# A change to a kernel

A Trainium2 kernel in Tile. Each change is traced through the code before it is run; then its result is given, and at the end why.

## The inputs

From the reference program:

~~~python
kernel_name = 'mk_macaron_d4_jaxref_r8_82cc13'
~~~

The reference program's inputs, by name, type and shape:

~~~text
L0_attn_x: float32 [2, 512, 256]
L0_attn_q_w: float32 [256, 256]
L0_attn_k_w: float32 [256, 256]
L0_attn_v_w: float32 [256, 256]
L0_attn_g_w: float32 [256, 256]
L0_attn_out_w: float32 [256, 256]
L0_attn_fc1_w: float32 [256, 1024]
L0_attn_fc1_b: float32 [1024]
L0_attn_fc2_w: float32 [1024, 256]
L0_attn_fc2_b: float32 [256]
L0_attn_retn_norm_w: float32 [256]
L0_attn_final_norm_w: float32 [256]
L0_ffn_wg_router: float32 [32, 256]
L0_ffn_w_gate: float32 [32, 256, 176]
L0_ffn_w_up: float32 [32, 256, 176]
L0_ffn_w_down: float32 [32, 176, 256]
L0_ffn_ws_gate: float32 [256, 352]
L0_ffn_ws_up: float32 [256, 352]
L0_ffn_ws_down: float32 [352, 256]
L1_attn_Wq: float32 [256, 256]
L1_attn_bq: float32 [256]
L1_attn_Wk: float32 [256, 256]
L1_attn_bk: float32 [256]
L1_attn_Wv: float32 [256, 256]
L1_attn_bv: float32 [256]
L1_attn_Wo: float32 [256, 256]
L1_attn_bo: float32 [256]
L1_attn_Wi: float32 [256, 1]
L1_attn_bi: float32 [1]
L1_ffn_weight: float32 [256, 256]
L1_ffn_bias: float32 [256]
L2_attn_W_in: float32 [256, 1288]
L2_attn_conv_w: float32 [768, 4]
L2_attn_conv_b: float32 [768]
L2_attn_dt_bias: float32 [8]
L2_attn_A_log: float32 [8]
L2_attn_D_param: float32 [8]
L2_attn_norm_w: float32 [512]
L2_attn_W_out: float32 [512, 256]
L2_ffn_wg: float32 [256, 8]
L2_ffn_W: float32 [8, 256, 256]
L2_ffn_b: float32 [8, 256]
L3_attn_in_proj_w: float32 [256, 8512]
L3_attn_conv_w: float32 [4352, 4]
L3_attn_conv_b: float32 [4352]
L3_attn_dt_bias: float32 [64]
L3_attn_A_log: float32 [64]
L3_attn_D_param: float32 [64]
L3_attn_norm_w: float32 [4096]
L3_attn_out_proj_w: float32 [4096, 256]
L3_ffn_gate_w: float32 [8, 256]
L3_ffn_w1: float32 [8, 256, 176]
L3_ffn_w2: float32 [8, 176, 256]
L3_ffn_w3: float32 [8, 256, 176]
L3_ffn_sw1: float32 [256, 176]
L3_ffn_sw2: float32 [176, 256]
L3_ffn_sw3: float32 [256, 176]
~~~

## The kernel

This version passes the check below. Parts that the changes do not touch are left out, as marked.

~~~python
from contextlib import ExitStack, contextmanager, nullcontext
from functools import partial
from itertools import groupby
import numpy as np
import concourse.bass as bass
import concourse.tile as tile
from concourse import mybir
F32 = mybir.dt.float32
AF = mybir.ActivationFunctionType
ALU = mybir.AluOpType
AX = mybir.AxisListType
I32 = mybir.dt.int32
PSUM = bass.MemoryType.PSUM
DRAM = bass.MemoryType.DRAM
P = 128
# ... lines 16 to 21 left out
NH, DH = 16, 16
WCOLS = 3072
_CST = {}
def _const_array():
# ... lines 26 to 41 left out
    at, out = 0, []
    for k, v in parts.items():
# ... lines 44 to 46 left out
        out.append(v)
    return np.ascontiguousarray(np.concatenate(out, 1))
def _retention_tables():
# ... lines 50 to 59 left out
    for base in (cos, sin * sign):
        rows = [(base[:, None, :] * g[:, :, None]).reshape(S, D) for g in (qf, kf)]
        tabs.append(np.concatenate(rows, 1))
# ... lines 63 to 67 left out
        self.flats, self.at, self.made = flats, [0] * len(flats), {}
# ... lines 69 to 78 left out
class Route:
# ... lines 80 to 108 left out
    def centre(self, c):
        self.net.centre(self.xns[c], c, *self.scales.pop(c))
# ... lines 111 to 114 left out
        pt = psum.tile([P, KD, P], F32, tag="mm", name="pt_r")
# ... lines 116 to 119 left out
        ps = psum.tile([P, self.E], F32, tag="mm", name="ps_lg")
# ... lines 121 to 138 left out
class Net:
# ... lines 140 to 156 left out
        at = sum(_CST[k][1] for k in ("ident", "le"))
# ... lines 158 to 183 left out
    def in_order(self, tail, engines=("PE", "Activation", "DVE", "Pool")):
# ... lines 185 to 206 left out
    def settle(self, b, n=CB, psum=None, adder=None):
        parts = self.pending.get(b, [])
        while len(parts) > CB - n:
            parts.pop(0)(psum, adder)
        if not parts:
            self.pending.pop(b, None)
    def prepare_next(self, behind=()):
        if self.ahead:
            ahead, self.ahead = self.ahead, None
            with ExitStack() as es:
                for i in behind:
                    es.enter_context(self.tc.issue_after(i))
                ahead()
    def last_on(self, engine):
        traced = self.nc.cur_bb.bb.instructions
        return next(i for i in reversed(traced) if i.engine.name == engine)
    def transpose_tokens(self, src, dst, psum, half, k):
        ps = psum.tile([P, S], F32, tag="mm", name="ps_tr")
        for j in range(CB):
            self.nc.tensor.transpose(ps[:, j * P : (j + 1) * P], src[:, j, k * P : (k + 1) * P], self.ident)
        self.evac(dst[:, k, half * S : (half + 1) * S], ps)
    def moment(self, pool, name, c):
        st = pool.tile([P, 6], F32, name=f"ln_st{name}")
        mv = pool.tile([P, 2], F32, name=f"ln_mv{name}")
        self.nc.vector.bn_stats(st, self.x[:, c, :])
        self.nc.vector.bn_aggr(mv, st)
# ... lines 233 to 243 left out
    def moments(self, pool, b):
        nc = self.nc
        self.settle(b)
        st = pool.tile([P, CB, 6], F32, name=f"ln_st{b}")
        mv = pool.tile([P, CB, 2], F32, name=f"ln_mv{b}")
        for cc in range(CB):
            nc.vector.bn_stats(st[:, cc, :], self.x[:, b * CB + cc, :])
            nc.vector.bn_aggr(mv[:, cc, :], st[:, cc, :])
# ... lines 252 to 260 left out
        for cc in range(CB):
# ... lines 262 to 270 left out
    turned = lowered = None
# ... lines 272 to 300 left out
            ps = [psum.tile([P, S], F32, tag="mm", name="ps_tr") for _ in range(KD)]
# ... lines 302 to 318 left out
    def rms(self, pool, out, h, w):
# ... lines 320 to 322 left out
        nc.vector.tensor_reduce(r, out, AX.X, ALU.add)
# ... lines 324 to 326 left out
    def topk(self, pool, out, s, e, k, b):
# ... lines 328 to 337 left out
        nc.vector.tensor_reduce(need, out, AX.X, ALU.add)
# ... lines 339 to 345 left out
        ps = psum.tile([P, CB, e], F32, tag="mm", name="ps_lg")
# ... lines 347 to 356 left out
        ps = psum.tile([P, KD, e], F32, tag="mm", name="ps_rt")
# ... lines 358 to 375 left out
        at = [(i * bw, min((i + 1) * bw, f)) for i in range(n)]
        return [(gv[:, :, a:b], uv[:, :, a:b], dv[: b - a, i, :], b - a) for i, (a, b) in enumerate(at)]
    def shared_unit(self, work, psA, psM, xT, blocks, half, scale):
        nc = self.nc
        cols = slice(half * S, (half + 1) * S)
        acc = [psA.tile([P, 2, D], F32, tag="acc", name=f"acc{i}") for i in range(2)]
        def front(gv, uv, bw):
            pg = psM.tile([P, S], F32, tag="mm", name="pg")
            pu = psM.tile([P, S], F32, tag="mm", name="pu")
# ... lines 385 to 409 left out
        for i in range(2):
            c0 = half * CB + 2 * i
            nc.vector.tensor_tensor(self.x[:, c0 : c0 + 2, :], self.x[:, c0 : c0 + 2, :], acc[i], ALU.add)
    def comb_transposed(self, pool, psum, comb, groups):
        ct = pool.tile([8, groups, T], F32, name="combT")
        for g in range(groups):
            for half in range(B):
                ps = psum.tile([8, S], F32, tag="mm", name="ps_ct")
                for j in range(CB):
                    self.nc.tensor.transpose(
                        ps[:, j * P : (j + 1) * P], comb[:, half * CB + j, g * 8 : (g + 1) * 8], self.ident
                    )
                self.evac(ct[:, g, half * S : (half + 1) * S], ps)
        return ct
    def slots(self, sb, tp, psM, mask, e, cap, r):
# ... lines 425 to 429 left out
        pos = psM.tile([P, NC + 1, e], F32, tag="mm", name="ps_pos")
# ... lines 431 to 439 left out
        nc.vector.tensor_reduce(full, pos[:, NC, :], AX.X, ALU.max)
# ... lines 441 to 504 left out
    def experts_sparse(self, ew, ps, xes, table, rows, lists, w, ex, f, tiles, beside=(), ahead=4, wp=None):
# ... lines 506 to 510 left out
        def load(e):
            t = wp.tile([P, 2 * (KD * f + D)], F32, tag="wo", name="wo") if wp else self.w("we")
# ... lines 513 to 517 left out
            self.loaded.append(self.last_on("SP"))
# ... lines 519 to 566 left out
        def down_(n, e, js, hT, wd):
# ... lines 568 to 577 left out
            for i, j in enumerate(js):
# ... lines 579 to 588 left out
                self.puts.append(put_rows)
        units = [(e, tiles[i : i + 2]) for e in ex for i in range(0, len(tiles), 2)]
        N = len(units)
        st, held = {}, {}
        def fetch(n):
# ... lines 594 to 596 left out
            st[n] = [held[e], gather(n, e, js)]
        for n in range(min(ahead, N)):
            fetch(n)
        for n in range(N + 2):
            if n + ahead < N:
                fetch(n + ahead)
            if n < N and n != 1:
                st[n].append(turn_x(n, st[n][1], len(units[n][1])))
            if 0 <= n - 2 < N:
                st[n - 2].append(turn_h(n - 2, st[n - 2][3], len(units[n - 2][1])))
            if 0 <= n - 1 < N:
                (wgu, _), xe, xeT = st[n - 1][:3]
                e, js = units[n - 1]
                st[n - 1].append(hidden(n - 1, e, xe, xeT, wgu, len(js)))
            if n == 1 and n < N:
                st[n].append(turn_x(n, st[n][1], len(units[n][1])))
            if 0 <= n - 2 < N:
                down_(n - 2, *units[n - 2], st[n - 2][4], st[n - 2][0][1])
                del st[n - 2]
            for _ in range(min(4, len(beside))):
                beside.pop(0)()
    def moe(self, pre, names, E, F, K, FS, PER, tiles, cap, r, scores, scale):
# ... lines 619 to 622 left out
        with ExitStack() as es:
# ... lines 624 to 627 left out
            with ExitStack() as fs:
# ... lines 629 to 633 left out
                with tc.tile_pool(name="ln", bufs=1) as lp:
# ... lines 635 to 644 left out
                    with self.in_order(tail, ("PE", "Activation")):
# ... lines 646 to 652 left out
                        normed = self.last_on("Pool")
# ... lines 654 to 657 left out
                if cap < T and new:
                    zero = lists.tile([P, D], F32, name="zero")
                    nc.vector.memset(zero, 0.0)
                    with tc.issue_after(normed):
                        for c in range(NC):
                            nc.gpsimd.dma_start(route.rv[c, :, :K, :], zero.unsqueeze(1).to_broadcast([P, K, D]))
                    normed = self.last_on("Pool")
# ... lines 665 to 671 left out
                    lists, sb, lambda: psL.tile([P, S], F32, tag="mm", name="ps_sl"), hl, row, r, 0, HI, PAD
# ... lines 673 to 676 left out
                nc.vector.tensor_reduce(m, s, AX.X, ALU.add)
# ... lines 678 to 683 left out
                with tc.issue_after(tail["PE"]) if left else nullcontext():
                    for half in range(B):
                        self.shared_unit(work, psA, psM, xT, blocks, half, 0.5)
# ... lines 687 to 689 left out
            with tc.tile_pool(name="f0p", bufs=1, space=PSUM) as psE:
# ... lines 691 to 701 left out
            with tc.tile_pool(name="f0q", bufs=1, space=PSUM) as psE:
                some = nc.values_load(over[0:1, 0:1], min_val=0, max_val=1)
                wp = es.enter_context(tc.tile_pool(name="f0o", bufs=3))
                with tc.If(some > 0):
                    rest = list(range(len(tiles), -(-cap // P)))
                    where = {}
                    with tc.tile_pool(name="f0r", bufs=1) as rp:
# ... lines 709 to 749 left out
    def l0_routed(self):
        nc = self.nc
        E, K = 32, 6
        def softmax(s, m):
            mb = m.unsqueeze(2).to_broadcast([P, CB, E])
            nc.vector.tensor_reduce(m, s, AX.X, ALU.max)
            nc.vector.tensor_tensor(s, s, mb, ALU.subtract)
            nc.scalar.activation(s, s, AF.Exp)
            nc.vector.tensor_reduce(m, s, AX.X, ALU.add)
# ... lines 759 to 775 left out
    def l0_weights(self):
        with self.tc.tile_pool(name="l0keep", bufs=1) as sb:
# ... lines 778 to 789 left out
    def l0_attn(self):
        nc, tc, a = self.nc, self.tc, self.a
        pre = "L0_attn_"
        HQ = 32
        NQ = P // HQ
        NG = NH // NQ
        assert NQ == NG
        with ExitStack() as es:
# ... lines 798 to 805 left out
            half = sb.tile([P, NH], F32, name="half")
            nc.gpsimd.memset(half, -0.5)
# ... lines 808 to 814 left out
            def scales(c):
# ... lines 816 to 821 left out
                nc.gpsimd.tensor_tensor(sc[:, c, :], sc[:, c, :], half[:, :2], ALU.pow)
            ts, vas, kvs = [], [], []
            for i in range(2):
                ts.append(sb.tile([P, 2, NH, HQ], F32, name=f"t{i}"))
                nc.gpsimd.memset(ts[i], 0.0)
            for i in range(4):
                vas.append(sb.tile([P, NH, HQ], F32, name=f"va{i}"))
                nc.gpsimd.memset(vas[i], 0.0)
                nc.gpsimd.memset(vas[i][:, :, DH : DH + 1], 1.0)
            for i in range(3):
                kvs.append(sb.tile([P, NG, P], F32, name=f"kv{i}"))
# ... lines 833 to 848 left out
            def turn_h(c):
                if c >= NC:
                    return
                hn = S_[c].pop("hn")
                pt = psM.tile([P, KD, P], F32, tag="mm", name="pt_h")
# ... lines 854 to 861 left out
                pq = psM.tile([P, 2 * D], F32, tag="mm", name="pq")
# ... lines 863 to 875 left out
            def rotated(c):
                t = S_[c]["t"] = ts[c % 2]
                t1, t2 = S_[c].pop("t1"), S_[c].pop("t2")
# ... lines 879 to 884 left out
            def project_vg(c):
                hT = S_[c].pop("hT")
                pv = psM.tile([P, 2, D], F32, tag="mm", name="pv")
# ... lines 888 to 904 left out
            def sums(c):
                cc, t, va = c % CB, S_[c].pop("t"), S_[c]["va"]
# ... lines 907 to 924 left out
            def scores(c):
                s = S_[c]
                qT, kT = s["qT"], s.pop("kT")
# ... lines 928 to 933 left out
                for r in range(NQ):
# ... lines 935 to 938 left out
                    s["sT"].append(sT)
            def values(c):
                s = S_[c]
                cc, va, sT, qT = c % CB, s.pop("va"), s.pop("sT"), s.pop("qT")
# ... lines 943 to 965 left out
            def gate(c):
                s = S_[c]
                oT, sg = s.pop("oT"), s.pop("sg")
                pt = psM.tile([P, NG, P], F32, tag="mm", name="pt_o")
# ... lines 970 to 983 left out
                nc.vector.tensor_reduce(ss, sq, AX.X, ALU.add)
# ... lines 985 to 987 left out
                nc.gpsimd.tensor_tensor(ss, ss, half, ALU.pow)
# ... lines 989 to 991 left out
            def turn_back(c):
                od = S_[c].pop("od")
                pt = psM.tile([P, KD, P], F32, tag="mm", name="pt_d")
# ... lines 995 to 999 left out
            def out(c):
                odT = S_[c].pop("odT")
                pw = psM.tile([P, D], F32, tag="mm", name="pw")
# ... lines 1003 to 1014 left out
            def mlp_in(b):
                bs = slice(b * CB, (b + 1) * CB)
                nc.vector.tensor_scalar(ssq[:, bs], ssq[:, bs], 1.0 / D, EPS, ALU.mult, ALU.add)
                nc.gpsimd.tensor_tensor(ssq[:, bs], ssq[:, bs], half[:, :CB], ALU.pow)
# ... lines 1019 to 1025 left out
                    pt = psM.tile([P, CB, P], F32, tag="mm", name="pt_m")
# ... lines 1027 to 1042 left out
                    py = psS.tile([P, D], F32, tag=f"s{cc % 4}", name="py")
# ... lines 1044 to 1137 left out
    def l1_ahead(self):
# ... lines 1139 to 1146 left out
        with tc.tile_pool(name="f1p", bufs=1) as sb, tc.tile_pool(name="f1pm", bufs=2, space=PSUM) as psM:
# ... lines 1148 to 1150 left out
            nc.vector.tensor_reduce(al, w, AX.X, ALU.add, apply_absolute_value=True)
# ... lines 1152 to 1159 left out
                ps = psM.tile([P, D], F32, tag="mm", name="ps_bw")
# ... lines 1161 to 1164 left out
    def l1(self):
# ... lines 1166 to 1171 left out
        HQ = 32
        NQ = P // HQ
        GH = P // DH
        NG = NH // NQ
        with ExitStack() as es:
# ... lines 1177 to 1187 left out
            above = sb.tile([P, NC], F32, name="above")
# ... lines 1189 to 1193 left out
            for b in range(B):
                vas.append(sb.tile([P, NH, HQ], F32, name=f"va{b}"))
                kbs.append(sb.tile([P, KD, 2, P], F32, name=f"kb{b}"))
# ... lines 1197 to 1203 left out
            def sum_products(c):
                ps = pss[c] = psM.tile([P, D], F32, tag="mm", name="ps_add")
                y, js = sums.pop(c), (4, 5, 0, 1)
                for j in js:
                    nc.tensor.matmul(ps, self.ident, y[:, j], start=(j == js[0]), stop=(j == js[-1]))
            def summed(c):
                xc = self.x[:, c, :]
                nc.vector.tensor_tensor(xc, xc, pss.pop(c), ALU.add)
# ... lines 1212 to 1214 left out
            def turn_x(c):
                fx = self.centre(sb.tile([P, D], F32, tag="fxn", name="fxn", bufs=3), c, *ms.pop(c))
                pt = psM.tile([P, KD, P], F32, tag="mm", name="pt")
# ... lines 1218 to 1222 left out
            def back_products(c):
                xT = xts.pop(c)
                ps = pys[c] = psM.tile([P, D], F32, tag="mm", name="ps_y")
                for k in range(KD):
                    nc.tensor.matmul(ps, xT[:, k, :], self.bwT[:, k, :], start=(k == 0), stop=(k == KD - 1))
            def back_out(c):
                nc.vector.tensor_tensor(self.x[:, c, :], self.x[:, c, :], pys.pop(c), ALU.add)
            def measure(c):
                ms[c] = self.scale(sb, f"a_{c}", c)
            def norm(c):
                self.centre(xn[:, c, :], c, *ms.pop(c))
                pt = psM.tile([P, KD, P], F32, tag="mm", name="pt_n")
# ... lines 1235 to 1239 left out
            def importance(b):
                pb = pbs[b] = psM.tile([P, S], F32, tag="mm", name="pb")
# ... lines 1242 to 1246 left out
                nc.scalar.activation(ibs[b], pbs.pop(b), AF.Identity, bias=bi)
            def own(b):
                pi = pbs[b] = psM.tile([P, CB], F32, tag="mm", name="pi")
# ... lines 1250 to 1253 left out
            def own_out(b):
                nc.vector.tensor_copy(imp[:, b * CB : (b + 1) * CB], pbs.pop(b))
# ... lines 1256 to 1287 left out
            def cut_out(b):
                cut = cuts[b] = sb.tile([P, 1], F32, name=f"cut{b}")
                nc.vector.tensor_reduce(cut, pxs.pop(b)[:, KD, 0:CB], AX.X, ALU.add)
# ... lines 1291 to 1294 left out
                pq = psM.tile([P, S], F32, tag="mm", name="pq")
# ... lines 1296 to 1309 left out
                    pxs[b] = psM.tile([P, KD + 1, P], F32, tag="mm", name="px")
# ... lines 1311 to 1330 left out
                pk = pks[b] = psM.tile([P, KD, P], F32, tag="mm", name="pk")
# ... lines 1332 to 1340 left out
            def keys_out(b, xk):
                used, pk = useds[b], pks.pop(b)
# ... lines 1343 to 1345 left out
                for j in range(2):
                    (nc.gpsimd if b else nc.vector).tensor_scalar(
                        kbs[b][:, :, j, :], kT, self.c["own"][:, j : j + 1], None, ALU.mult
                    )
            pvs = {}
            def vals(b, xk):
                value_products(b, xk)
                vals_out(b, xk)
            def value_products(b, xk):
                pv = pvs[b] = psM.tile([P, D], F32, tag="mm", name="pv")
                for k in range(KD):
                    nc.tensor.matmul(pv, xk[:, k, :], wt[:, k, 2, :], start=(k == 0), stop=(k == KD - 1))
            def vals_out(b, xk):
                uc = sbe.tile([P, 1], F32, tag="uc", name="uc", bufs=2)
                nc.vector.tensor_scalar(uc, self.c["icol"][:, 0:1], cuts[b], None, ALU.is_lt)
                vt = sbe.tile([P, D], F32, tag="vt", name="vt", bufs=2)
                nc.vector.tensor_tensor(vt, pvs.pop(b), bv, ALU.add)
                (nc.gpsimd if b else nc.vector).tensor_scalar(
                    vas[b][:, :, 0:DH], vt.rearrange("p (h d) -> p h d", h=NH), uc, None, ALU.mult
                )
            st, po, outs = {}, {}, {}
            def products(n):
                c, m = n // 2, n % 2
                for r in range(NQ):
                    q = slice(r * HQ, (r + 1) * HQ)
                    nc.tensor.matmul(
                        score[:, r, m], qT[q, m, c * P : (c + 1) * P], kbs[c // CB][q, m], start=True, stop=True
                    )
            def lowered(n):
                c, m = n // 2, n % 2
                half = score[:, :, m]
                mh = mx[:, c, m * GH : (m + 1) * GH].rearrange("p (r j) -> p r j", j=2)
# ... lines 1378 to 1383 stand in the diff
                wt = self.w("w4")[:, : KD * 4 * D].rearrange("p (k n d) -> p k n d", k=KD, n=4)
                for n, name in enumerate(("Wq", "Wk", "Wv", "Wo")):
                    nc.sync.dma_start(wt[:, :, n, :], a[pre + name].rearrange("(k p) d -> p k d", p=P))
                turn_w8(psM, 4)
                self.warm(psM, 5)
                tail = {}
                for c in range(NC):
                    with self.in_order(tail):
                        if 0 <= c - 2 < NC:
                            back_products(c - 2)
                        if c < NC:
                            sum_products(c)
                            pair(c + 1)
                        if 0 <= c - 2 < NC:
                            back_out(c - 2)
                        if 0 <= c - 1 < NC:
                            turn_x(c - 1)
                        if 0 <= c - 3 < NC:
                            measure(c - 3)
                        if c >= 4:
                            norm(c - 4)
                        if c < NC:
                            summed(c)
                    if c == CB:
                        turns = [self.mixer_constants(p, nh, sb) for p, nh in (("L2_attn_", 8), ("L3_attn_", 64))]
                    if c == 1:
                        nc.gpsimd.tensor_copy(wib, wi.to_broadcast([P, KD, P]))
                        nc.vector.tensor_scalar(bqs, bq, DH**-0.5, None, ALU.mult)
                for b in range(B):
                    nc.gpsimd.memset(vas[b], 0.0)
# ... lines 1414 to 1421 stand in the diff
                    turn_x(7)
                    importance(0)
                    back_out(6)
                    measure(6)
                    norm(4)
                    own(0)
                    norm(5)
                    own_out(0)
                    back_products(7)
                    ranks(0, 0)
                    back_out(7)
                    measure(7)
                    for m in range(KD):
                        queries(0, m)
                    turn_w8(psM, 2)
                    norm(6)
                    ranks(0, 1)
                    norm(7)
                    ranks(0, 2)
                    ranks(0, 3)
                with self.in_order(tail, ("PE", "Activation", "DVE")):
                    importance(1)
                    places(0)
                    crowd(0, [0])
                    own(1)
                    crowd(0, [1])
                    chosen(0)
                    own_out(1)
                    cut_product(0)
                    xk = crowded(0)
                    ranks(1, 0)
                    key_products(0, xk)
                    cut_out(0)
                    value_products(0, xk)
                    turn_w8(psM)
# ... lines 1457 to 1469 stand in the diff
                    pt = psM.tile([P, NQ, P], F32, tag=f"t{i}", name=f"ps_t{i}")
                    for h in range(NQ):
                        nc.tensor.transpose(pt[:, h, :], p[:, i * NQ + h, :], self.ident)
                    pT = sb.tile([P, NQ, P], F32, tag=f"pT{i}", name=f"pT{i}", bufs=2)
                    nc.scalar.copy(pT, pt)
                    st[n].append(pT)
            def values(n):
                c, m = n // 2, n % 2
                if m == 0:
                    po[c] = psM.tile([P, NG, P], F32, tag="o", name="po")
                for i, pT in enumerate(st.pop(n)):
                    g = 2 * m + i
                    for h in range(NQ):
                        nc.tensor.matmul(
                            po[c][h * HQ : (h + 1) * HQ, g, :],
                            vas[c // CB][:, g * NQ + h, :],
                            pT[:, h, :],
                            start=(g == 0),
                            stop=True,
                            skip_group_check=True,
                        )
            oTs, pts, o2s, pws, fxs = {}, {}, {}, {}, {}
            def take_o(c):
                oTs[c] = sb.tile([P, NG, P], F32, tag="oT", name="oT", bufs=2)
                nc.scalar.copy(oTs[c], po.pop(c))
            def turn_o(c):
                oT = oTs.pop(c)
                pt = pts[c] = psM.tile([P, NG, P], F32, tag="o", name="pt_o")
                for g in range(NG):
                    nc.tensor.transpose(pt[:, g, :], oT[:, g, :], self.ident)
            def divide(c):
                p3 = pts.pop(c).rearrange("p g (h d) -> p (g h) d", d=HQ)
# ... lines 1502 to 1507 left out
                outs[c] = o.rearrange("p h d -> p (h d)")
            def turn_back(c):
                of = outs.pop(c)
                pt = psM.tile([P, KD, P], F32, tag="mm", name="pt2")
                for k in range(KD):
                    nc.tensor.transpose(pt[:, k, :], of[:, k * P : (k + 1) * P], self.ident)
                o2s[c] = sb.tile([P, KD, P], F32, tag="oT2", name="oT2", bufs=2)
                nc.scalar.copy(o2s[c], pt)
            def project(c):
                oT2 = o2s.pop(c)
                pw = pws[c] = psM.tile([P, D], F32, tag="mm", name="pw")
                for k in range(KD):
                    nc.tensor.matmul(pw, oT2[:, k, :], wt[:, k, 3, :], start=(k == 0), stop=(k == KD - 1))
            def projected(c):
                xc = self.x[:, c, :]
                nc.vector.tensor_tensor(xc, xc, pws.pop(c), ALU.add)
                front(c)
            def centre_x(c):
                fxs[c] = self.centre(sb.tile([P, D], F32, tag="fxn", name="fxn", bufs=3), c, *ms.pop(c))
                nc.gpsimd.tensor_tensor(self.x[:, c, :], self.x[:, c, :], self.hb, ALU.add)
            def turn_fx(c):
                fx = fxs.pop(c)
                pt = psM.tile([P, KD, P], F32, tag="mm", name="pt")
                for k in range(KD):
                    nc.tensor.transpose(pt[:, k, :], fx[:, k * P : (k + 1) * P], self.ident)
                xts[c] = sb.tile([P, KD, P], F32, tag="fxT", name="fxT", bufs=3)
                nc.scalar.copy(xts[c], pt)
            nth = 1
            N = 2 * NC
            xk = None
            def within(f, k):
                if k >= 0 and k % 2 == 0 and k // 2 < NC:
# ... lines 1540 to 1546 stand in the diff
                    if n == 0:
                        ranks(1, 1)
                    elif n == 1:
                        ranks(1, 2)
                        ranks(1, 3)
                    elif n == 2:
                        places(1)
                        chosen(1)
                    elif n == 3:
                        xk = crowded(1)
                        cut_out(1)
                    elif n == 5:
                        vals_out(1, xk)
                    within(projected, n - 4)
                    within(divide, n - 3)
                    if n == 4:
# ... lines 1563 to 1568 stand in the diff
                    within(take_o, n - 2)
                    within(turn_back, n - 3)
                    within(turn_fx, n - 6)
                    if n < N:
                        turn(n)
                    if n == 2:
                        crowd(1)
                        cut_product(1)
                    elif n == 4:
                        value_products(1, xk)
                    within(turn_o, n - 2)
                    within(project, n - 3)
                    within(back_products, n - 6)
                    if n + 1 < N:
                        lowered(n + 1)
                        self.lowered = self.last_on("DVE")
    def l2_turned(self):
        nc, tc, a = self.nc, self.tc, self.a
        E = 8
        pre = "L2_ffn_"
        self.l2es = ExitStack()
        keep = self.l2es.enter_context(tc.tile_pool(name="f2keep", bufs=1))
        self.w8T = keep.tile([P, KD, E, D], F32, name="w8T")
        self.b8 = keep.tile([E, D], F32, name="b8")
        self.wg8 = keep.tile([P, KD, E], F32, name="wg8")
        nc.sync.dma_start(self.wg8, a[pre + "wg"].rearrange("(k p) e -> p k e", p=P))
        nc.sync.dma_start(self.b8, a[pre + "b"])
        halves = []
        for e0 in range(0, E, 4):
            wn = self.w("w8")[:, : 4 * KD * D].rearrange("p (e c d) -> p e c d", e=4, c=KD)
            for e in range(4):
                nc.sync.dma_start(wn[:, e], a[pre + "W"][e0 + e].rearrange("(c p) d -> p c d", p=P))
            halves.append(wn)
        def turns():
            for h, wn in enumerate(halves):
                for k in range(KD):
                    for e2 in range(0, 4, 2):
                        psM, copy = yield
                        ps = psM.tile([P, 2, KD, P], F32, tag="mm", name="ps_w8")
                        for e in range(2):
                            for c in range(KD):
                                nc.tensor.transpose(
                                    ps[:, e, c, :], wn[:, e2 + e, c, k * P : (k + 1) * P], self.ident
                                )
                        copy(
                            self.w8T[:, k, 4 * h + e2 : 4 * h + e2 + 2, :].rearrange("p e d -> p (e d)"),
                            ps.rearrange("p e c d -> p (e c d)"),
                        )
            yield
        g = turns()
# ... lines 1619 to 1621 left out
    def l2_weights(self):
        with self.l2es:
            with self.tc.tile_pool(name="f2into", bufs=1) as p:
# ... lines 1625 to 1627 left out
    def l2_ffn(self):
        nc, tc = self.nc, self.tc
        E = 8
        with ExitStack() as es:
            sb = es.enter_context(tc.tile_pool(name="f2", bufs=3))
            st = es.enter_context(tc.tile_pool(name="f2s", bufs=1))
# ... lines 1634 to 1647 left out
            def next_measure(c):
                if into is not None and 0 <= c < NC:
                    nms[c] = self.scale(st, f"n{c}", c)
            def next_turn(c):
                if c not in nms:
                    return
                xn = self.centre(sb.tile([P, D], F32, tag="nxn", name="nxn"), c, *nms.pop(c))
                pt = psM.tile([P, KD, P], F32, tag="mm", name="pt_nx")
# ... lines 1656 to 1658 left out
            def measure(c):
                with tc.issue_after(self.lowered) if self.lowered else nullcontext():
                    ms[c] = self.scale(st, c, c)
            def turn(c):
                if c == NC:
                    return
                xn = self.centre(sb.tile([P, D], F32, tag="xn", name="xn"), c, *ms.pop(c))
                pt = psM.tile([P, KD, P], F32, tag="mm", name="pt")
# ... lines 1667 to 1670 left out
            def gates(c):
# ... lines 1672 to 1676 left out
                m, t, r = (st.tile([P, 1], F32, name=f"{n}{c}") for n in ("m", "t", "r"))
                lg = sb.tile([P, E], F32, tag="lg", name="lg")
                oh = sb.tile([P, E], F32, tag="oh", name="oh")
                w = ws[c] = st.tile([P, E], F32, name=f"w{c}")
                nc.vector.tensor_reduce(m, pl, AX.X, ALU.max)
                nc.vector.tensor_scalar(lg, pl, m, None, ALU.subtract)
                nc.scalar.activation(w, lg, AF.Exp)
                nc.vector.scalar_tensor_tensor(oh, lg, 0.0, self.c["desc"], ALU.is_equal, ALU.mult)
                nc.vector.tensor_reduce(t, oh, AX.X, ALU.max)
                nc.vector.tensor_scalar(oh, oh, t, 0.5, ALU.is_equal, ALU.mult)
                nc.vector.tensor_reduce(r, w, AX.X, ALU.add)
# ... lines 1688 to 1693 left out
                ps = (psY if c else psM).tile([P, 2, D], F32, tag="mm", name="ps_y")
# ... lines 1695 to 1712 left out
                pb = psM.tile([P, D], F32, tag="mm", name="pb")
# ... lines 1714 to 1727 left out
            for c in range(-1, NC):
# ... lines 1729 to 1737 left out
                with self.in_order(tail, ("PE",)):
# ... lines 1739 to 1751 left out
            with self.in_order(tail, ("PE",)):
# ... lines 1753 to 1758 left out
            self.lowered = None
# ... lines 1760 to 1781 left out
            pt = psum.tile([P, 7, R], F32, tag="mm", name="pt_c")
# ... lines 1783 to 1794 left out
    def mamba(self, pre, win, wout, nh):
# ... lines 1796 to 1798 left out
        NG = nh // HG
        GC = HG * HP
        NM = GC // P
        NX = DI // P
        TOP = 85.0
        few = NG == 1
        wname, win, wout = win, a[pre + win], a[pre + wout]
        with ExitStack() as es:
# ... lines 1807 to 1827 left out
            def decay_sums(b, nb, aux):
# ... lines 1829 to 1833 left out
                pd = (psA if few else psM).tile(sh, F32, tag="py" if few else "mm", name="pd")
                for cc in range(nb * CB):
                    c = b * CB + cc
                    if few and c == NC - 1:
# ... lines 1838 to 1844 left out
                if b == 0:
                    nc.scalar.activation(nA, prm[:, 1, :], AF.Exp)
                nc.vector.tensor_scalar(d, t1, 0.0, None, ALU.max)
                nc.scalar.activation(t1, t2, AF.Exp)
# ... lines 1849 to 1862 left out
                ps = [(psM if i else aux).tile([nh, S], F32, tag="mm" if i or aux is psM else "py", name="ps_row") for i in range(nb)]
# ... lines 1864 to 1873 left out
                for i in range(nb):
                    nc.vector.tensor_copy(cr[:, 0, i * S : (i + 1) * S], ps[i])
                    nc.scalar.activation(cr[:, 1, i * S : (i + 1) * S], ps[i], AF.Exp)
# ... lines 1877 to 1890 left out
                nc.scalar.activation(falls[:, :, bs, :], ps, AF.Exp)
# ... lines 1892 to 1898 left out
                pp = psM.tile([P, S], F32, tag="mm", name="pp")
# ... lines 1900 to 1919 left out
                pb = psM.tile([P, CB, P], F32, tag="mm", name="pb")
                pm = psM.tile([P, CB, P], F32, tag="mm", name="pm") if b else M
# ... lines 1922 to 1933 left out
                if pm is not M:
                    nc.scalar.copy(M, m)
            def bp(t):
                return t.unsqueeze(2).to_broadcast([P, HG, HP])
            wxs = {}
            def fetch_wx(b, g):
                wxs[b, g] = wk.tile([P, KD, GC], F32, tag="wx", name="wx")
                nc.sync.dma_start(
                    wxs[b, g], win[:, DI + g * GC : DI + (g + 1) * GC].rearrange("(k p) f -> p k f", p=P)
                )
            wts = {}
            def fetch_wt(b, g):
                wt = self.w("wt")
                wz = wt[:, : KD * GC].rearrange("p (k f) -> p k f", k=KD)
                wo = wt[:, KD * GC : KD * GC + NM * D].rearrange("p (c d) -> p c d", d=D)
                gc = slice(g * GC, (g + 1) * GC)
                nc.sync.dma_start(wz, win[:, gc].rearrange("(k p) f -> p k f", p=P))
                nc.sync.dma_start(wo, wout[gc, :].rearrange("(c p) d -> p c d", p=P))
                wts[b, g] = wz, wo
            def new_unit(b, g):
                u = {"g": g, "b": b}
                if (b, g) not in wts:
                    fetch_wt(b, g)
                u["wz"], u["wo"] = wts.pop((b, g))
                u["wx"] = wxs.pop((b, g))
                u["xt"] = self.w("xt")[:, : CB * GC].rearrange("p (c f) -> p c f", c=CB)
                u["xc"] = wk.tile([P, NM, S], F32, tag="xc", name="xc")
                u["state"] = wk.tile([P, HG, HP], F32, tag="state", name="state")
                return u
            def prep_front(u, m):
                wo, g = u["wo"], u["g"]
                taps, silu = conv(u["wx"][:, :, m * P : (m + 1) * P], g * NM + m, u["b"], u["xc"][:, m, :])
# ... lines 1966 to 1972 stand in the diff
                return taps, rest
            def prep_back(u, m):
                pt = psM.tile([P, CB, P], F32, tag="mm", name="pt")
                for cc in range(CB):
                    nc.tensor.transpose(pt[:, cc, :], u["xc"][:, m, cc * P : (cc + 1) * P], self.ident)
                nc.scalar.copy(u["xt"][:, :, m * P : (m + 1) * P], pt)
                n = u["g"] * NM + m
                if u["b"] == u["g"] == 0:
                    nc.gpsimd.tensor_scalar(u["xc"][:, m, :], u["xc"][:, m, :], dcol[:, n : n + 1], None, ALU.mult)
                else:
                    nc.scalar.mul(u["xc"][:, m, :], u["xc"][:, m, :], dcol[:, n : n + 1])
            def fetch(u, cc):
                c = u["b"] * CB + cc
                k = {"u": u, "cc": cc, "c": c, "hs": slice(u["g"] * HG, (u["g"] + 1) * HG)}
                if cc % 2 == 0:
                    lms[u["b"], u["g"]] = wk.tile([P, 2, HG, P], F32, tag="lm", name="lm")
                k["lm2"] = lms[u["b"], u["g"]]
                k["lm"] = k["lm2"][:, cc % 2]
                hp = slice(u["g"] * HG * P, (u["g"] + 1) * HG * P)
                nc.sync.dma_start(k["lm"].rearrange("p h t -> p (h t)"), rows[0, c, hp].partition_broadcast(P))
                if cc > 0:
                    k["ce"] = wk.tile([P, HG, P], F32, tag="ce", name="ce", bufs=3)
                    nc.sync.dma_start(
                        k["ce"].rearrange("p h t -> p (h t)"), rows[1, c, hp].partition_broadcast(P)
                    )
                return k
            def exponents(k):
                for h in range(HG):
                    n = k["u"]["g"] * HG + h
                    nc.vector.scalar_tensor_tensor(
                        k["lm"][:, h, :], k["lm"][:, h, :], jb[:, k["c"], n : n + 1], top, ALU.add, ALU.min
                    )
            def raised(k):
                nc.scalar.activation(k["lm2"], k["lm2"], AF.Exp)
            def raised_alone(k):
                nc.scalar.activation(k["lm"], k["lm"], AF.Exp)
# ... lines 2009 to 2016 left out
            def z_gate(k):
                u, c = k["u"], k["c"]
                pz = psM.tile([P, NM, P], F32, tag="mm", name="pz")
                for m in range(NM):
# ... lines 2021 to 2028 left out
                k["sg"] = wk.tile([P, NM, P], F32, tag="sg", name="sg")
# ... lines 2030 to 2036 left out
            def main(k):
                u, cc, c, state = k["u"], k["cc"], k["c"], k["u"]["state"]
                py = k["py"] = psA.tile([P, NM, P], F32, tag="py", name="py")
                for m in range(NM):
                    srcs = [(u["xt"][:, cc, :], k["lm"])]
                    if cc > 0:
                        srcs.append((state.rearrange("p h d -> p (h d)"), k["ce"]))
# ... lines 2044 to 2051 left out
                                stop=(n == len(srcs) - 1),
                                skip_group_check=True,
                            )
                if 0 < cc < CB - 1:
                    nc.gpsimd.tensor_tensor(state, state, bp(cd[:, c, k["hs"]]), ALU.mult)
            def new_state(k):
                cc, c, state = k["cc"], k["c"], k["u"]["state"]
                if cc < CB - 1:
                    pst = psM.tile([P, HG, HP], F32, tag="mm", name="pst")
                    nc.tensor.matmul(pst, Bt[:, c, :], k["xd"], start=True, stop=True)
                    if cc == 0:
                        nc.scalar.copy(state, pst)
                    else:
                        nc.vector.tensor_tensor(state, state, pst, ALU.add)
            sqs = sb.tile([P, CB, GC], F32, name="sqs")
            def gate(k):
                u, cc, py = k["u"], k["cc"], k["py"]
                y = k["y"] = wk.tile([P, NM, P], F32, tag="y", name="y")
                nc.vector.tensor_tensor(y, u["xc"][:, :, cc * P : (cc + 1) * P], py, ALU.add)
                nc.gpsimd.tensor_tensor(y, y, k["sg"], ALU.mult)
            def squares(k):
                u, cc = k["u"], k["cc"]
                yf = k["y"].rearrange("p m t -> p (m t)")
                if u["g"] == 0:
                    nc.scalar.activation(sqs[:, cc, :], yf, AF.Square)
                else:
                    sq = wk.tile([P, GC], F32, tag="sq", name="sq")
                    nc.scalar.activation(sq, yf, AF.Square)
                    nc.gpsimd.tensor_tensor(sqs[:, cc, :], sqs[:, cc, :], sq, ALU.add)
            sqm = {}
            def all_squares(k):
                cc = k["cc"]
# ... lines 2084 to 2092 stand in the diff
                for m in range(NM):
                    nc.tensor.matmul(
                        yacc[cc // 2][:, cc % 2, :],
                        k["y"][:, m, :],
                        u["wo"][:, m, :],
                        start=(u["g"] == 0 and m == 0 and cc % 2 == 0),
                        stop=(u["g"] == NG - 1 and m == NM - 1),
                        skip_group_check=True,
                    )
            def add_row(b):
                pr = psM.tile([P, CB], F32, tag="mm", name="pr")
                for cc in range(CB):
                    nc.tensor.matmul(pr[:, cc : cc + 1], sqm[0][:, cc, :], self.ones[:, 0:1], start=True, stop=True)
                rs = wk.tile([P, CB], F32, tag="rs", name="rs")
                self.rsqrt(rs, pr, scale=1.0 / DI)
                for cc in range(CB):
                    xc = self.x[:, b * CB + cc, :]
                    nc.vector.scalar_tensor_tensor(
                        xc, yacc[cc // 2][:, cc % 2, :], rs[:, cc : cc + 1], xc, ALU.mult, ALU.add
                    )
            assert NM == CB
            us = {}
            order = [(b, g) for b in range(B) for g in range(NG)]
            steps = [(n, cc) for n in range(len(order)) for cc in range(CB)]
            NS = len(steps)
            def unit(n):
                if n not in us:
                    us[n] = new_unit(*order[n])
                return us[n]
            ks, lms = {}, {}
            def chunk(s):
                if s < NS and s not in ks:
                    ks[s] = fetch(unit(steps[s][0]), steps[s][1])
            def both(parts):
                for p in parts:
                    p()
            later = {}
            tail = {}
            def fill(n):
                for _ in range(n):
                    nc.tensor.matmul(yacc[0][:, 0, :], self.ident, self.c["le"][:, :D], start=True, stop=True)
            with self.in_order(tail, ("PE", "Activation", "DVE")):
# ... lines 2135 to 2140 stand in the diff
                if few:
                    b_taps, b_silu = conv_b(0)
                    c_taps, c_silu = conv_c(0)
                    self.last()
                    unit(0)
                    b_taps()
                    x = [prep_front(us[0], 0)]
                    c_taps()
                    x[0][0]()
                    next(d0)
                    next(d0)
# ... lines 2152 to 2157 stand in the diff
                    b_taps, b_silu = conv_b(0)
                    next(d0)
                    b_taps()
                    unit(0)
                    self.settle(1, adder=nc.gpsimd)
                    c_taps, c_silu = conv_c(0)
                    next(d0)
                    x = [prep_front(us[0], 0), prep_front(us[0], 1)]
                    next(d0)
                    c_taps()
                fetch_wx(*order[1])
                fetch_wt(*order[1])
                next(d0)
                for i in range(3):
                    chunk(i)
                if not few:
                    fill(5)
# ... lines 2175 to 2181 stand in the diff
                    x.append(prep_front(us[0], 2))
# ... lines 2183 to 2189 stand in the diff
                    next(d0)
                pm = products(0)
                x[2][1]()
                x[3][0]()
                mask(pm)
                prep_back(us[0], 0)
                prep_back(us[0], 1)
                x[3][1]()
                exponents(ks[0])
                prep_back(us[0], 2)
                raised_alone(ks[0])
                prep_back(us[0], NM - 1)
                next(d0)
                exponents(ks[1])
                masked(ks[0])
                raised_alone(ks[1])
                next(d0, None)
                if not few:
                    parts = [lambda: measure(1), None, lambda: norm(1), lambda: turn(1, 0), lambda: turn(1, 1)]
                    parts += [d1.__next__] * 7 + [lambda: next(d1, None)]
                    later = {i: [f] for i, f in enumerate(parts) if f}
                back = None
            if not few:
                route = self.next_route()
                first = NS - 7
                parts = [lambda: (route.load(), route.measure(0), route.measure(1))]
                parts += [lambda: (route.measure(2), route.measure(3), route.centre(0))]
                parts += [lambda: (route.weights(psM), route.centre(1), route.centre(2))]
                parts += [lambda: (route.centre(3), route.turn(0, psM), route.turn(1, psM))]
                parts += [lambda: (route.store(0, nc.sync), route.turn(2, psM), route.turn(3, psM), route.logit(0, psM))]
                parts += [lambda: (route.logit(1, psM), route.logit(2, psM)), lambda: route.logit(3, psM)]
                later.update({first + i: [f] for i, f in enumerate(parts)})
            convs = ((0, 0), (0, 1)) if few else ((NG - 4, CB - 1), (NG - 3, CB - 1))
            for s in range(NS):
# ... lines 2224 to 2226 left out
                k, ahead = ks[s], s + 2 < NS
                with self.in_order(tail):
                    if s > 0:
                        squares(ks[s - 1])
                    if cc == 0 and n + 2 < len(order):
                        fetch_wx(*order[n + 2])
                    if cc == 2 and n + 2 < len(order):
                        fetch_wt(*order[n + 2])
                    chunk(s + 3)
                    if cc % 2 and ahead:
                        exponents(ks[s + 2])
                    elif cc % 2 == 0 and s > 0:
                        masked(k)
                    rest = None
                    if nxt:
                        taps, rest = prep_front(unit(n + 1), cc)
                        taps()
                    if back:
                        prep_back(*back)
                        back = None
                    if 0 < s and s + 1 < NS:
                        z_gate(ks[s + 1])
                    to_end(k)
                    if rest:
                        rest()
                        back = (us[n + 1], cc)
                    if cc % 2 and ahead:
                        raised(ks[s + 1])
                    elif cc % 2 == 0:
                        masked(ks[s + 1])
                    if s + 1 < NS:
# ... lines 2258 to 2263 stand in the diff
                    both(later.get(s, ()))
                    if cc % 2 == 0 and ahead:
                        exponents(ks[s + 2])
                    if s > 0:
                        all_squares(ks[s - 1])
                        project(ks.pop(s - 1))
# ... lines 2270 to 2276 stand in the diff
                        both(conv_c(1))
                    elif last and cc == CB - 1:
                        mask(products(1))
            squares(ks[NS - 1])
            all_squares(ks[NS - 1])
            project(ks.pop(NS - 1))
            add_row(B - 1)
    def l2_attn(self):
        self.mamba("L2_attn_", "W_in", "W_out", 8)
    def l3_attn_ahead(self):
        self.mamba_ahead("L3_attn_", "in_proj_w", 64)
    def l3_attn(self):
        self.mamba("L3_attn_", "in_proj_w", "out_proj_w", 64)
    def store(self):
        for b in range(B):
            for cc in range(CB):
                self.settle(b, cc + 1)
                self.nc.sync.dma_start(self.out[b, cc * P : (cc + 1) * P, :], self.x[:, b * CB + cc, :])
STAGES = [
    "l0_ffn", "l0_attn", "l0_ffn",
    "l1",
    "l2_ffn", "l2_attn", "l2_ffn",
    "l3_ffn", "l3_attn", "l3_ffn",
]
def macaron_kernel(tc, a, out, stages=STAGES):
    with ExitStack() as ctx:
        net = Net(ctx, tc, a, out)
        at = 0
        first = getattr(net, stages[0] + "_ahead", None)
        if first:
            first()
# ... lines 2308 to 2332 left out
~~~

## The check

Each version is built for the chip and then run in the instruction-level simulator with its race detector on. The run must end, and the outputs must be finite and agree with the reference within bounds. A version can fail by a data race, a semaphore race, a deadlock, NaN or inf, wrong values, a read of memory that it has not written, or a refusal by the build. The simulator fills memory that was never written with NaN and refuses most reads of bytes that still belong to an earlier tile. Tile gives a tile its slot at its first write; tiles of one tag take their slots in the order in which the code first writes them, while other ready work may be reordered; a deadlock over slots is found when the kernel is built.

## Change 1, to the kernel above

~~~diff
--- before.py
+++ after.py
@@ -1378,6 +1378,8 @@
                 nc.vector.tensor_reduce(mh, half, AX.X, ALU.max)
                 p = st[n] = sb.tile([P, NQ, 2, P], F32, tag="p", name="p", bufs=3)
                 nc.vector.tensor_tensor(p, half, mh.unsqueeze(3).to_broadcast([P, NQ, 2, P]), ALU.subtract)
+            def raised(n):
+                nc.scalar.activation(st[n], st[n], AF.Exp)
             with tc.tile_pool(name="a1m", bufs=4, space=PSUM) as psM:
                 self.pending.clear()
                 pair(0)
@@ -1414,8 +1416,6 @@
                     nc.gpsimd.tensor_copy(
                         vas[b][:, :, DH : DH + 1], self.c["weight"].unsqueeze(1).to_broadcast([P, NH, 1])
                     )
-                for f in turns:
-                    f(psM)
                 with self.in_order(tail):
                     back_products(6)
                     measure(5)
@@ -1457,13 +1457,12 @@
                     keys_out(0, xk)
                     products(0)
                     vals_out(0, xk)
+                    lowered(0)
+                    raised(0)
                     for m in range(KD):
                         queries(1, m)
                     turn_w8(psM)
-                    lowered(0)
             psM = es.enter_context(tc.tile_pool(name="a1n", bufs=1, space=PSUM))
-            def raised(n):
-                nc.scalar.activation(st[n], st[n], AF.Exp)
             def turn(n):
                 p, st[n] = st[n].rearrange("p r j k -> p (r j) k"), []
                 for i in range(2):
@@ -1540,7 +1539,7 @@
                     f(k // 2)
             with self.in_order({}):
                 for n in range(N + 6):
-                    if n < N:
+                    if 0 < n < N:
                         raised(n)
                     if n + 1 < N:
                         products(n + 1)
@@ -1563,6 +1562,8 @@
                         key_products(1, xk)
                         keys_out(1, xk)
                     within(back_out, n - 7)
+                    if n in (N + 1, N + 3):
+                        turns.pop(0)(psM)
                     within(centre_x, n - 5)
                     if 0 <= n - 1 < N:
                         values(n - 1)
@@ -1966,7 +1967,8 @@
                 def rest():
                     w = nw[:, g * NM + m : g * NM + m + 1]
                     if u["b"] == g == 0:
-                        nc.gpsimd.tensor_scalar(wo[:, m, :], wo[:, m, :], w, None, ALU.mult)
+                        with tc.issue_after(begun):
+                            nc.gpsimd.tensor_scalar(wo[:, m, :], wo[:, m, :], w, None, ALU.mult)
                     else:
                         nc.scalar.mul(wo[:, m, :], wo[:, m, :], w)
                     silu()
@@ -2084,9 +2086,14 @@
                 if k["u"]["g"] == NG - 1:
                     if cc == 0:
                         sqm[0] = wk.tile([P, CB, P], F32, tag="cr", name="sqm", bufs=1)
-                    nc.vector.tensor_reduce(
-                        sqm[0][:, cc, :], sqs[:, cc, :].rearrange("p (m t) -> p t m", m=NM), AX.X, ALU.add
-                    )
+                    if few:
+                        half = sqs[:, cc, : 2 * P]
+                        nc.gpsimd.tensor_tensor(half, half, sqs[:, cc, 2 * P :], ALU.add)
+                        nc.gpsimd.tensor_tensor(sqm[0][:, cc, :], half[:, :P], half[:, P:], ALU.add)
+                    else:
+                        nc.vector.tensor_reduce(
+                            sqm[0][:, cc, :], sqs[:, cc, :].rearrange("p (m t) -> p t m", m=NM), AX.X, ALU.add
+                        )
             yacc = [psA.tile([P, 2, D], F32, name=f"yacc{i}") for i in range(CB // 2)]
             def project(k):
                 u, cc = k["u"], k["cc"]
@@ -2135,6 +2142,7 @@
                 if not few:
                     self.warm(psM, 18)
                 row(0)
+                begun = self.last_on("PE")
                 fetch_wx(*order[0])
                 d0 = decay_sums(0, B if few else 1, psA)
                 d1 = None if few else decay_sums(1, 1, psM)
@@ -2152,6 +2160,7 @@
                     x.append(prep_front(us[0], 1))
                     next(d0)
                     next(d0)
+                    x.append(prep_front(us[0], 2))
                     x[1][0]()
                 else:
                     next(d0)
@@ -2175,7 +2184,7 @@
                     x[0][0]()
                     next(d0)
                 if few:
-                    x.append(prep_front(us[0], 2))
+                    x.append(prep_front(us[0], 3))
                 b_silu()
                 c_silu()
                 if not few:
@@ -2183,7 +2192,7 @@
                 x[0][1]()
                 if not few:
                     x[1][0]()
-                x.append(prep_front(us[0], 3))
+                    x.append(prep_front(us[0], 3))
                 x[1][1]()
                 x[2][0]()
                 if few:
@@ -2258,6 +2267,7 @@
                         from_start(ks[s + 1])
                     main(k)
                     if s == 0:
+                        new_state(k)
                         z_gate(k)
                         z_gate(ks[1])
                     gate(k)
@@ -2270,7 +2280,8 @@
                 if s > 0 and n and cc == 0 and order[n][1] == 0:
                     add_row(order[n - 1][0])
                 with self.in_order(tail):
-                    new_state(k)
+                    if s > 0:
+                        new_state(k)
                     if (n, cc) == convs[0]:
                         both(conv_b(1))
                     elif (n, cc) == convs[1]:
~~~

### Trace

1. The hunks in order.
- `raised` is defined earlier; it works in place on `st[n]` (tag "p", bufs=3).
- `for f in turns: f(psM)` leaves pool "a1m" (bufs=4).
- `lowered(0)` moves ahead of `queries(1, m)`, and `raised(0)` joins it.
- The later `raised` definition goes, and the loop calls it only for `0 < n < N`.
- `turns.pop(0)(psM)` runs at n = N+1 and N+3, in pool "a1n" (bufs=1, tag "mm").
- In mamba, `rest` wraps one Pool multiply in `issue_after(begun)`.
- `all_squares` for `few` uses two Pool adds on `sqs` in place of a DVE reduce into `sqm` (tag "cr").
- `begun = self.last_on("PE")` follows `row(0)`.
- For `few`, `prep_front` 2 and 3 come earlier; otherwise 3 stays where it was.
- `new_state` of s=0 moves inside the first block, between `main` and `z_gate`.

2. Exponent of unit 0. Is `st` bound, and is p written first? `st, po, outs = {}, {}, {}` precedes the definition. The order is `products(0)`, `vals_out(0, xk)`, `lowered(0)`, `raised(0)`. `lowered(0)` stores `p = st[n] = sb.tile(...)` and writes all of p with the subtract, then ACT applies Exp in place. The loop skips n=0, so no double Exp: n=0 goes straight to `products(1)` and later `turn(0)`, which reads an exponentiated p. n=1 is raised after `lowered(1)` at the end of trip 0. N = 16; the last raised is 15. Each unit is raised exactly once.

3. Inputs of the moved `lowered(0)`. It reads `score[:, :, 0]`, written by `products(0)` from `qT[q, 0, 0:128]` and `kbs[0]`. `queries(0, m)` and `keys_out(0, xk)` both stand before it. `queries(1, m)` supplies columns for the second batch, read only from c=4. `score` is used both inside a1m and after it, so it does not belong to the pool that closes. This closes.

4. Do both `turns` run, and is the slot free? `range(N + 6)` is 0..21; N+1 = 17 and N+3 = 19 both occur, and the list has two entries. The "mm" slot of a1n is single, so the order of users matters. `within` acts only on even k. On odd n come `back_out(n-7)`, `turn_back(n-3)` and `project(n-3)`; on even n come `projected(n-4)`, `turn_fx(n-6)` and `back_products(n-6)`.

5. Trip 16: `projected(6)` reads the pw written on trip 15, `turn_fx` on k=10 (c=5) writes pt and copies it out, and `back_products(5)` writes ps_y. Trip 17: `back_out` with k=10 reads ps_y of c=5, and then the first turn takes "mm". Next `turn_back(7)` and `project(7)` take it in turn. Trip 18: `projected(7)`, `turn_fx(6)`, `back_products(6)`. Trip 19: `back_out(6)`, then the second turn. A tile left unread in "mm" across the call would stop under `in_order`, but each call stands right after the only read of the pending one. No cycle over this slot, provided the callable drains its own tile.

6. Size of pt_c, `[P, 7, R]`. Could it need more than a bank? In a1m it was one of 4 buffers beside score, which is `[P, NQ, 2, P]` = 4·2·128·4 = 4096 bytes, two banks. Two banks each would make 8 + 2 = 10 of 8. So it is one bank, and the a1n slot already holds one bank. The PSUM total of a1n does not grow. Its sources come from `sb`, which lives until the `ExitStack` of l1 ends. The body of `mixer_constants` is left out, including whether its source tiles share a tag. The results serve the mambas, which come after `l2_ffn`.

7. `begun`. It is a closure variable of `mamba`, bound before the first call of any `rest`. Can `last_on("PE")` find nothing? In l3 `self.warm(psM, 18)` puts PE work in the block after the `If` of the routed ffn; in l2 the preceding `l2_ffn` has matmuls and no `If` is seen in its printed lines. `issue_after` ties instructions traced on the PE engine, while the wrapped one is on Pool, so either no edge appears or one to an earlier instruction. Neither makes a cycle, and the data dependences of `wo` remain Tile's.

8. The new sum. NM = CB = 4, so GC = 512, and the old reduce added columns t, 128+t, 256+t, 384+t. Now `half` is columns 0..255 and receives 256..511; then `half[:, :P] + half[:, P:]` gives (t + 256+t) + (128+t + 384+t). The same four terms, shape [128, 128] on both sides. GPSIMD operands are all SBUF fp32, which is legal.

9. Is the overwritten `sqs` read again? `few` means NG == 1, so g is always 0 and `squares` writes `sqs[:, cc, :]` by ACT Square before every use. The accumulating branch is never taken. The next batch rewrites it. The second add reads what the first wrote on Pool: the Trainium skill warns that consecutive Pool instructions are no barrier between cores, but here each core reads only its own 16 partitions, and Tile tracks the dependency besides. The first operand equals the output address for address, so in-place is elementwise. `sqm[0]` is made at cc=0 of each batch: for batch 1 that is s=5, after `add_row(0)` at s=4, so the single "cr" slot is released by then.

10. Order of `x`. Few: 0, then 1, 2, and later 3 replaces the old append of 2; the final append is under `not few`. Indices 0..3 match positions. Not few: 0 and 1, then 2 after `c_silu()`, then 3: unchanged.

11. Slots in conv. Fronts not yet tapped: conv_b and conv_c already gave two; now fronts 1 and 2 are open before `x[1][0]()`, and then 2 and 3 before `x[2][0]()`. The maximum stays two. If some tile lived from front to silu, the count before `b_silu()` would rise from 5 (b, c, 0, 1, 2) to 6. The lines of conv between `pp` and its return are left out; the destination passed is `u["xc"][:, m, :]`, a full tile, so a per-front accumulator is not shown to exist. This remains open.

12. `new_state` at s=0. It reads `Bt[:, 0, :]` (before the loop, `products(0)`) and `k["xd"]`. `to_end(k)` stands before `main(k)`; its body is left out, but of the calls now skipped over `z_gate`, `gate` and `exponents` write other keys in their printed lines. cc=0 copies pst into state; `main` at cc=0 uses no state. The first reader is `main` at s=1. pst is drained by the ACT copy directly after its matmul, before pz asks for a slot. For s > 0 the old place holds, so each chunk updates once. The second block may be empty at s=0, as it already is for cc=3 outside the conv steps and the step of `mask(products(1))`.

13. Weighing. No printed line gives a fault. The riskiest new access is the turn tile in the single "mm" slot of a1n, closed by `within(back_out, n - 7)` directly ahead of it. The remaining doubt is the hidden conv tiles and the sources in `mixer_constants`, either of which would show as a deadlock. The forecast is a pass.

Verdict before the run: it passes the check (chance of passing: 84 in 100).

### Result

The version passed the check. It also gave the right result on a Trainium2 chip.

## Why change 1 passed

A near version deadlocked:

~~~text
DeadlockException: Deadlock detected!
Tile pt_c_10114 (needed by I-10115, InstMatmult from kernel.py::1785) is waiting for a slot of tag 'mm' of pool 'a1n' (bufs=1); all of that tag's slots are held by ps_y_10110.
If the tiles on a line above must be live at the same time, raise bufs= for their tag or give some of them another tag.
  line 2341, in kernel: nc, arrays = build(inputs)
  line 2336, in build: with tile.TileContext(nc) as tc:
~~~

From that version to this one:

~~~diff
--- before.py
+++ after.py
@@ -1563,4 +1563,6 @@
                         keys_out(1, xk)
                     within(back_out, n - 7)
+                    if n in (N + 1, N + 3):
+                        turns.pop(0)(psM)
                     within(centre_x, n - 5)
                     if 0 <= n - 1 < N:
@@ -1579,6 +1581,4 @@
                     within(project, n - 3)
                     within(back_products, n - 6)
-                    if n in (N, N + 2):
-                        turns.pop(0)(psM)
                     if n + 1 < N:
                         lowered(n + 1)
~~~

The easiest place to break was the single "mm" slot of pool "a1n" (bufs=1) under `self.in_order({})`. With N = 16, trip 17 runs `within(back_out, n - 7)` for c=5. This is the only read of the `ps_y` that `back_products(5)` wrote on trip 16. The new `turns.pop(0)(psM)` stands on the next lines, so no "mm" tile awaits a later reader. Trip 19 repeats this for c=6, and `turn_back`, `project` or `turn_fx` come only afterwards.

The near version made the call `if n in (N, N + 2)`, directly after `within(back_products, n - 6)`. The slot then held a `ps_y` whose reader comes one trip later. The message says so: `pt_c_10114` waits for 'mm' of 'a1n', held by `ps_y_10110`. Likely this is c=5 on trip 16, and likely the turn's own evacuation, in lines left out, stands before `back_out` in the kept engine order, so the release waits on the tile that waits for it.

The deciding rule comes from the message and the check's text: one slot, first writes in code order, so under the engine order that `self.in_order({})` keeps, the pending tile's reader should be written before the next tile. The build found that deadlock, so the near version gave no program for a chip. This version also gave the right result on one.

The trace in hindsight. Step 5 decided it, finding each call "right after the only read of the pending one". Step 6 is false in "`[P, NQ, 2, P]` = 4·2·128·4 = 4096 bytes, two banks". That is `half = score[:, :, m]`; with the m axis, `score` holds 4·2·2·128 floats, 8192 bytes, four banks. Two banks per "mm" buffer would thus make 8 + 4 = 12, not 10, so the one-bank conclusion stands more firmly. Steps 6 and 11 rested on left-out lines (`mixer_constants`, conv). The pass settles that the `pt_c` sources and six open fronts fit without deadlock. Steps 9 and 10 recount correctly.

To carry over. When a PSUM user moves into an ordered software pipeline whose tag has one buffer, list by trip which tile holds the slot at the insertion point, and check that its last reader is written before the new tile's first write.
